# A change to a kernel

A Trainium2 kernel in raw Bass. Each change is traced through the code before it is run; then its result is given, and at the end why.

## The inputs

From the reference program:

~~~python
kernel_name = 'mk_conv_attn_hybrid_d2_conv_nchw128_r2_6cfd5d'
~~~

The reference program's inputs, by name, type and shape:

~~~text
x: float32 [2, 64, 32, 32]
L0_conv_Wq: float32 [64, 64]
L0_conv_bq: float32 [64]
L0_conv_Wk: float32 [64, 64]
L0_conv_bk: float32 [64]
L0_conv_Wv: float32 [64, 64]
L0_conv_bv: float32 [64]
L0_conv_Wo: float32 [64, 64]
L0_conv_bo: float32 [64]
L0_conv_gn_w: float32 [64]
L0_conv_gn_b: float32 [64]
L1_attn_v_matrix: float32 [4, 8, 1, 64, 64]
L1_attn_q_matrix: float32 [4, 8, 1, 64, 64]
L1_ffn_router_w: float32 [64, 8]
L1_ffn_router_b: float32 [8]
L1_ffn_expert_w: float32 [8, 64, 64]
L1_ffn_expert_b: float32 [8, 64]
~~~

## The kernel

This version passes the check below. Parts that the changes do not touch are left out, as marked.

~~~python
from contextlib import ExitStack
from concourse import mybir
ALU = mybir.AluOpType
ACT = mybir.ActivationFunctionType
AX_X = mybir.AxisListType.X
AX_XY = mybir.AxisListType.XY
AX_XYZ = mybir.AxisListType.XYZ
F32 = mybir.dt.float32
F32R = mybir.dt.float32r
BF16 = mybir.dt.bfloat16
U32 = mybir.dt.uint32
P = 128
B = 2
C = 64
N = 1024
H = 8
DH = C // H
NH = 512
HALVES = N // NH
TT = N // P
QB = 256
QT = QB // P
PP = H // 2
BLOCKS = [(b, pp, qh) for b in range(B) for pp in range(PP) for qh in range(HALVES)]
UNITS = TT * len(BLOCKS)
HT = NH // P
VW = 32
VU = 16
V_COLS = VW + VU
LAYERS = 4
NHEAD = 8
E = 8
SCALE = float(DH) ** -0.5
EPS = 1e-5
PARTS = 3
HG = 4
MAX_ROW = 96
SPLIT = 2
OPERAND_LOADS = 10
COMBOS = SPLIT * SPLIT
HEAD_AT = 64
TOP_ROW = COMBOS * DH
HALF_ROWS = 64
SCORE_ROWS = TOP_ROW + SPLIT
CHUNKS = (("q", 0), ("k", 0), ("k", 1), ("q", 1))
BY_POOL_CHUNK = 3
CHUNK_BANKS = (4, 5, 6, 7)
SECOND_BANK = 2
WARM_COLS = 256
SMALL_BANK = 3
FIRST_IDLE = 30
TOGETHER = 2
RUNS = UNITS // TOGETHER
RUNS_OF = TT // TOGETHER
PAIRS_OF = 2 * TOGETHER
PHASE = 3
VALUES_LAG = 4
MAX_BANKS = 4
ROWS_AHEAD = 3
LEAD = TT + 2
CATCH_UP = (0, 1)
V_TILES = {2: (0, 1), 5: (1, 3), 6: (3, 5), 7: (5, 7), 8: (7, 8)}
FILL = 8
DIRECT = 2
NORM_LAG = 3
NORM_GROUPS = ((0, 6), (6, 12))
NORM_AFTER = 5
LAST = len(BLOCKS) - 1
OUT_GROUPS = [(blk, blk + 1) for blk in range(0, LAST - 1, 2)] + [(LAST - 1,), (LAST,)]
OUT_OF = {blk: o for o, blks in enumerate(OUT_GROUPS) for blk in blks}
LAST_OUT = len(OUT_GROUPS) - 1
LATE = LAST_OUT - 2
LATE_BLOCKS = OUT_GROUPS[LATE][0]
ATTN_T_BANKS = (6, 0, 4)
ST_BANKS = (4, 5, 6)
WIDE_BANKS = (0, 4, 2)
WIDE_SMALL = 6
PV_BANK = 7
P_RING = 8
IN_REST = 10
IN_GATES = 12
PROJ_BANKS = (1, 3, 2)
QUARTER = N // P // 4
LN1_ORDER = (2, 3, 0, 1)
PIECES = ((0, 4), (4, 6), (6, 8))
ZT_BANK = 6
YT_BANKS = (0, 1, 2, 3)
GT_BANKS = (4, 5)
GB_BANKS = (0, 1, 2, 3, 4, 5)
MOE_BANKS = (6, 7)
OUT_PIECES = ((0, NH), (NH, NH + QB), (NH + QB, N))
MOE = [(c, b, k) for c in range(2) for k in range(E // 2) for b in range(B)]
BY_POOL = [i for i in range(B, len(MOE) - B) if i % 3 == 2]
BY_DVE = [i for i in range(len(MOE)) if i not in BY_POOL]
SCALED = 6
def conv_attn_hybrid_kernel(nc, x, wqk, sel, wv, wo, cols, bv_row, vt, q_pairs, router, expw, expb, rb_row, consts, cbf, ones, out):
    with ExitStack() as ctx:
        def sb(name, shape, dt=F32):
            return ctx.enter_context(nc.sbuf_tensor(name, shape, dt))
        def sem(name):
            return ctx.enter_context(nc.semaphore(name))
        parts_dram = nc.dram_tensor("parts_scratch", (B, SPLIT, P, N), F32, kind="Internal").ap()
        psum = ctx.enter_context(nc.psum_tensor("psum", [P, 8, 512], F32))
# ... lines 104 to 144 left out
        o_sb = sb("o_sb", [P, 2, QB])
        o_tok = sb("o_tok", [P, len(BLOCKS), HT * 2, DH + 1])
        rden = sb("rden", [P, len(BLOCKS), HT, 2])
        attn = sb("attn", [P, TT, B, C])
        spare_q = early
        y = spare_q[:, 0:2 * N].rearrange("p (t b u c) -> p t b u c", t=TT, b=B, u=2)
        yt2 = spare_q[:, 2 * N:4 * N].rearrange("p (b n) -> p b n", b=B)
        res = spare_q[:, 4 * N:5 * N]
        scaled = spare_q[:, 5 * N:5 * N + SCALED * NH].rearrange("p (i n) -> p i n", n=NH)
        spare = probs[:].rearrange("p u j n -> p (u j n)").rearrange("p (a n) -> p a n", n=N)
# ... lines 155 to 173 left out
        u_l = sb("u_l", [P, C])
        tt_l = sb("tt_l", [P, C])
        tt_f = sb("tt_f", [P, C])
        cen_rw = sb("cen_rw", [P, P + B * E])
        lg, lg2, cand, hot1, hot2, gates, gate_rest = (
            spare[:, 0, i * TT * B * E:(i + 1) * TT * B * E].rearrange("p (a e) -> p a e", e=E) for i in range(7))
        m1 = sb("m1", [P, TT * B])
        m2 = sb("m2", [P, TT * B])
        pick = sb("pick", [P, TT * B])
        dlt = sb("dlt", [P, TT * B])
        ed = sb("ed", [P, TT * B])
        gate1 = sb("gate1", [P, TT * B])
        gate_part = sb("gate_part", [P, TT, P], BF16)
        gate_t = spare[:, 5, 0:N // 2].bitcast(BF16)
        expb_part = sb("expb_part", [P, 3, P], BF16)
        expb_rest = sb("expb_rest", [P, P])
        names = (
            "warm w_rep_zero in_x0 in_x1 in_w in_cols in_eye in_wqk1 in_v in_c in_bv idle_ready eye_rep_ready k_units_ready tops_zero marks_ready w_rep_ready k_rep_ready rep_part_ready fill_ready padded in_fill "
            "eps_ready attn_t_by_act v_middle_zero share_ready halves_zero in_gates maxima_done small_full rep_cols_ready rep_full rep_act rep_dve rep_pool first_row_in ident_r_ready v_out parts0 parts0_in parts1 in_rest zeroed_v v_ready qk_full v_full "
            "slot_full slot_free st_full st_done rden_ready normed late_rows_full late_row_in late_t_full late_normed last_full last_normed attn_t_full attn_t_copied pv_done o_copied out_written pool_chain max_split "
            "dve_chain proj_full crw_full crw_ready mean_ready off_full mean_full neg_mean_ready off_sq_ready var_full centred off_avg_ready "
            "x_shifted t1_ready cen1_full sq1_ready z_ready gram0_full zt_full zt_ready gv_full gv_act gv_dve "
            "m_full w_ready u_full u_ready tt_full tt_ready gram_full gram_ready tt_n_full tt_n_ready tt_cen_full tt_cen_ready cen2_full sq2_ready "
            "y_ready yt_full yt_ready logits_read delta_ready exp2_ready gate_zeroed gate_split gt_full "
            "gt0_ready var_ready root_ready rstd_ready gt1_ready gb_full gb_copied scaled_dve scaled_pool moe_done out_done expb_split").split()
        S = {n: sem(n) for n in names}
        ops_in = [sem(f"ops_in{slot}") for slot in range(B * PP)]
        mrow_in = [sem(f"mrow_in{i}") for i in range(2)]
        parts_out = [sem(f"parts_out{b}") for b in range(B)]
        def max_jobs(g):
            start = LEAD + TOGETHER * (g + sum(e < g for e in CATCH_UP))
            return [v for v in range(start, start + TOGETHER * (1 + (g in CATCH_UP))) if v < UNITS]
        def rep_rows(tile, w, i):
            return tile[:, w, HEAD_AT * i:HEAD_AT * i + TOP_ROW].rearrange("p (r d) -> p r d", d=DH)
        def head_weights(w, i):
            return (wqk_sb[:, 0:1, :].rearrange("p o (d v) -> p o d v", d=DH)[:, :, :, w * H + i]
                    .broadcast_to([P, COMBOS, DH]))
        def head_units(w, i):
            return (ident.rearrange("p (o d v) -> p o d v", o=1, d=DH)[:, :, :, w * H + i]
                    .broadcast_to([P, COMBOS, DH]))
        def max_of(v):
            blk, k = divmod(v, TT)
            return blk, k // 2, 1 - k % 2
        def scores_of(g):
            a, b = TOGETHER * g, TOGETHER * g + 1
            return [(a, 0), (b, 0), (a, 1), (b, 1)] if max_jobs(g) else [(a, 0), (a, 1), (b, 0), (b, 1)]
        def ends_phase(p):
            return p % PHASE == PHASE - 1
        def phase_end_from(p):
            return p + (PHASE - 1 - p) % PHASE
        FIRST_WIDE = min(g for g in range(RUNS) if not max_jobs(g))
        WIDE_PAIR = PAIRS_OF * FIRST_WIDE
# ... lines 226 to 235 left out
        def rows_pair(blk):
            return phase_end_from(PAIRS_OF * (RUNS_OF * blk - ROWS_AHEAD) + PAIRS_OF - 1)
        def output_pair(o):
            return out_done_at[o] + 2 * PHASE
        SECOND_ROWS = phase_end_from(PAIRS_OF * len(CATCH_UP))
        def small_jobs(p):
            jobs = []
            if p == SECOND_ROWS:
                jobs.append(("max_r", 1, 0))
            jobs += [("out_t", o, 0) for o in out_done_at if o < LATE and output_pair(o) == p]
            jobs += [("max_t", blk, 0) for blk in range(DIRECT, LAST) if rows_pair(blk) == p]
            return jobs
        ST_JOBS = [("max_r", 0, 0)]
        for g in range(RUNS):
# ... lines 250 to 255 left out
            if g in CATCH_UP:
                ST_JOBS.append(("qk", CATCH_UP.index(g), 0))
        st_index = {job: q for q, job in enumerate(ST_JOBS)}
        first_wide = min(n for kind, n, _ in ST_JOBS if kind == "unit")
        wide_at = st_index["unit", first_wide, 0]
        def st_banks(q):
            kind, n, _ = ST_JOBS[q]
            if kind == "unit":
                bank = WIDE_BANKS[(n - first_wide) % len(WIDE_BANKS)]
                return (bank, bank + 1)
            return (ST_BANKS[q % len(ST_BANKS)],)
        def st_before(q):
            return max((p for p in range(q) if set(st_banks(p)) & set(st_banks(q))), default=-1)
# ... lines 269 to 272 left out
        def divided_at(blk):
            return [(first, end) for first, end in NORM_GROUPS if end - 1 + NORM_LAG == blk]
        def exp_of(u, h):
            return st_index["unit", u, 0] if u >= first_wide else st_index["scores", u, h]
        block = ctx.enter_context(nc.Block())
        @block.sync
        def _(sp):
# ... lines 280 to 286 left out
            def ones_rows(b):
                sp.wait_ge(S["fill_ready"], 1)
                sp.wait_ge(S["padded"], 2 * (b + 1))
                slots = slice(1, PP) if b == 0 else slice(PP, B * PP)
                for i in range(2):
                    at = HEAD_AT * i + TOP_ROW
                    sp.dma_start(kop[at:at + SPLIT, slots, :].rearrange("p a (c n) -> p (a c) n", n=NH).bitcast(F32),
                                 fill[:, 0:1, :].broadcast_to([SPLIT, HALVES * (slots.stop - slots.start), NH])
                                 ).then_inc(S["in_fill"], 16)
            def store_parts(b):
                sp.wait_ge(S[f"parts{b}"], HALVES)
                for s in range(SPLIT):
                    sp.dma_start(parts_dram[b, s, :, :], part[s][:, b, :]).then_inc(parts_out[b], 16)
            def operands(slot):
                b, pp = divmod(slot, PP)
                sp.wait_ge(parts_out[b], 16 * SPLIT)
                rows = parts_dram[b].rearrange("s (d v) n -> (s d) v n", d=DH)
                for i in range(2):
                    q, k = 2 * pp + i, H + 2 * pp + i
                    for op, v, at, first, size in ((qop, q, 0, 0, 2 * DH), (kop, k, 0, 0, 2 * DH),
                                                   (qop, q, 2 * DH, 0, 2 * DH), (kop, k, 2 * DH, DH, DH),
                                                   (kop, k, 3 * DH, 0, DH)):
                        to = HEAD_AT * i + at
                        sp.dma_start(op[to:to + size, slot, :].bitcast(F32),
                                     rows[first:first + size, v, :]).then_inc(ops_in[slot], 16)
            def max_rows(i):
                b, pp, qh = BLOCKS[i]
                sp.wait_ge(S["st_done"], st_index["max_t", i, 0] + 1)
                for h in range(2):
                    at = HEAD_AT * h + TOP_ROW
                    sp.dma_start(qop[at:at + SPLIT, b * PP + pp, qh * NH:(qh + 1) * NH].bitcast(F32),
                                 max_row[h * SPLIT * HT:(h + 1) * SPLIT * HT, i % 2, :]).then_inc(mrow_in[i % 2], 16)
# ... lines 319 to 332 left out
            operands(5)
            max_rows(6)
            operands(6)
            max_rows(7)
            operands(7)
            for at, source in ((weight_sb[:], consts[:, 6 * P:6 * P + E]), (cen_rw[:, 0:P], consts[:, P:2 * P]),
                               (rw_sb[:], router), (wo_sb[:], wo), (expw_sb[:], expw),
                               (rb_sb[:], rb_row),
                               (eye2_sb[:], consts[:, 6 * P + E:])):
                sp.dma_start(at, source).then_inc(S["in_rest"], 16)
            max_rows(8)
            sp.dma_start(vt_sb[:], vt).then_inc(S["in_rest"], 16)
            max_rows(9)
            sp.dma_start(q_pair[:], q_pairs).then_inc(S["in_rest"], 16)
            sp.wait_ge(S["halves_zero"], 2)
            for b in range(B):
                for part_ in range(3):
                    to, at = b * HALF_ROWS + part_ * E, (part_ * B + b) * E
                    sp.dma_start(expb_sb[to:to + E, :], expb[at:at + E, :]).then_inc(S["in_gates"], 16)
                    sp.dma_start(select[to:to + E, :, :],
                                 cbf[at:at + E, (1 + b * (E // 2)) * P:(1 + (b + 1) * (E // 2)) * P]
                                 .rearrange("p (k n) -> p k n", n=P)).then_inc(S["in_gates"], 16)
            for i in range(10, LAST):
                max_rows(i)
            for n, (first, end) in enumerate(OUT_PIECES):
                sp.wait_ge(S["out_done"], n + 1)
                sp.dma_start(out[:, first:end], res[:, first:end]).then_inc(S["out_written"], 16)
            sp.wait_ge(S["out_written"], 16 * len(OUT_PIECES))
        @block.tensor
        def _(pe):
            pe.wait_ge(S["idle_ready"], 1)
            for _ in range(FIRST_IDLE):
                nc.tensor.matmul(psum[:, ST_BANKS[0], 0:P], idle[:, 0:P], idle[:],
                                 start=True, stop=True, skip_group_check=True)
            def rep_constants():
                pe.wait_ge(S["eye_rep_ready"], 2)
                pe.wait_ge(S["k_units_ready"], 2)
                pe.wait_ge(S["in_cols"], 16)
                for w in range(2):
                    last = nc.tensor.matmul(psum[:, SMALL_BANK, w:w + 1], eye_rep[:, w, :], cols_sb[:, 0:1],
                                            start=True, stop=True, skip_group_check=True)
                last.then_inc(S["small_full"], 1)
            def replicated(i, bank, first, end):
                what, hf = CHUNKS[i]
                nc.tensor.matmul(psum[:, bank, 0:end - first], w_rep[:, int(what == "k"), :],
                                 x_sb[:, hf * NH + first:hf * NH + end], start=True, stop=True).then_inc(S["rep_full"], 1)
            pe.wait_ge(S["w_rep_ready"], 1)
            pe.wait_ge(S["in_x0"], 16)
            replicated(0, CHUNK_BANKS[0], 0, QB)
# ... lines 382 to 388 left out
            def queries_and_keys(b, hf, bank):
                return nc.tensor.matmul(psum[:, bank, :], wqk_sb[:, b, :], x_sb[:, hf * NH:(hf + 1) * NH],
                                        start=True, stop=True)
            def half_queries_and_keys(b, hf, c, bank):
                return nc.tensor.matmul(psum[:, bank, c * QB:(c + 1) * QB], wqk_sb[:, b, :],
                                        x_sb[:, hf * NH + c * QB:hf * NH + (c + 1) * QB], start=True, stop=True,
                                        skip_group_check=True)
            def v_tiles(first, end):
                for t in range(first, end):
                    last = nc.tensor.matmul(psum[:, 6 + t // 4, (t % 4) * P:(t % 4 + 1) * P], x_sb[:, t * P:(t + 1) * P],
                                            wv_sb[:], start=True, stop=True, skip_group_check=True)
                    if t % 4 == 3:
                        last.then_inc(S["v_full"], 1)
# ... lines 402 to 423 left out
            def st_free(job):
                q = st_index[job]
                if st_before(q) >= 0:
                    pe.wait_ge(S["st_done"], st_before(q) + 1)
                return st_banks(q)[0]
# ... lines 429 to 456 left out
            def rows_of_max(blk, bank):
                pe.wait_ge(S["max_split"], blk + 1)
                for t in range(HT):
                    last = nc.tensor.matmul(psum[:, bank, t * P:(t + 1) * P], max_wide[:, t, :], ident_r[:],
                                            start=True, stop=True, skip_group_check=True)
                return last
            def first_rows(blk):
                rows_of_max(blk, st_free(("max_r", blk, 0))).then_inc(S["st_full"], 1)
            def fill(n, bank, at, start):
                for _ in range(n):
                    nc.tensor.matmul(psum[:, bank, at:at + P], idle[:, 0:P], idle[:],
                                     start=start, stop=True, skip_group_check=True)
            def maxima_to_rows(blk):
                pe.wait_ge(S["max_split"], blk + 1)
                bank = st_free(("max_t", blk, 0))
                nc.tensor.transpose(psum[0:SPLIT * 2 * HT, bank, 0:P], max_part[:, blk % 2, :, :, :].rearrange("p h s t -> p (h s t)"),
                                    ident).then_inc(S["st_full"], 1)
            def output_to_tokens(o, bank):
                pe.wait_ge(S["o_copied"], o + 1)
                for q in range(QT):
                    last = nc.tensor.transpose(psum[:, bank, q * P:(q + 1) * P],
                                               o_sb[:, o % 2, q * P:(q + 1) * P], ident)
                return last
            def attn_to_channels(i):
                if i == 0:
                    pe.wait_ge(S["slot_free"], HALVES * UNITS)
                    pe.wait_ge(S["normed"], LATE_BLOCKS)
                    pe.wait_ge(S["late_normed"], LAST_OUT - LATE)
                else:
                    pe.wait_ge(S["last_normed"], 1)
                for q, tile in enumerate(range(*PIECES[i])):
                    last = nc.tensor.transpose(psum[:, ATTN_T_BANKS[i], q * P:(q + 1) * P], attn[:, tile, :, :], ident)
                last.then_inc(S["attn_t_full"], 1)
# ... lines 490 to 515 left out
            def values_until(n):
                while half_units[0] < n:
                    u, first = divmod(half_units[0], 2)
                    end = 2 if first or half_units[0] + 2 <= n else 1
                    values(u, first, end)
                    half_units[0] += end - first
            def small_work(p):
                for kind, n, _ in small_jobs(p):
                    if kind == "max_r":
                        first_rows(n)
                    elif kind == "max_t":
                        maxima_to_rows(n)
                    else:
                        output_to_tokens(n, st_free((kind, n, 0))).then_inc(S["st_full"], 1)
            def after_pair(p):
                if p == SECOND_ROWS:
                    small_work(p)
                if p in values_goal:
                    values_until(values_goal[p])
                if p != SECOND_ROWS:
                    small_work(p)
            def keep_warm(n, bank):
                for _ in range(n):
                    nc.tensor.matmul(psum[:, bank, 0:WARM_COLS], ident_bf, cbf_sb[:, 1:1 + WARM_COLS // P, :],
                                     start=True, stop=True, skip_group_check=True)
# ... lines 541 to 553 left out
            for v in range(LEAD):
# ... lines 555 to 563 left out
                elif v == 6:
                    pe.wait_ge(S["rep_act"], len(CHUNKS) + 1)
                if v in V_TILES:
                    v_tiles(*V_TILES[v])
# ... lines 568 to 608 left out
            def units(first, end):
                for u in range(first, end):
                    for h in range(2):
                        scores(u, h)
            def late_output(o):
                if o == LATE:
                    pe.wait_ge(S["late_row_in"], 2)
                else:
                    pe.wait_ge(S["late_normed"], o - LATE)
                output_to_tokens(o, WIDE_SMALL).then_inc(S["late_t_full"], 1)
# ... lines 619 to 647 left out
            def column(bank, left, right, start, stop):
                return nc.tensor.matmul(psum[:, bank, 0:1], left, right, start=start, stop=stop, skip_group_check=True)
            def subtract_mean(i):
                first, end = PIECES[i]
                n = (end - first) * P
                nc.tensor.matmul(psum[:, PROJ_BANKS[i], 0:n], ident, neg_mean[:].broadcast_to([P, n]),
                                 start=False, stop=True, skip_group_check=True).then_inc(S["centred"], 1)
# ... lines 655 to 675 left out
            def image(b):
                return slice(b * C, (b + 1) * C)
# ... lines 678 to 683 left out
            def tokens_to_channels(first):
                for t in range(first, first + 2):
                    last = nc.tensor.transpose(psum[:, ZT_BANK, (t % 4) * P:(t % 4 + 1) * P], z[:, t, :], ident)
                if t % 4 == 3:
                    last.then_inc(S["zt_full"], 1)
            def by_image(bank, left, right):
                for b in range(B):
                    last = nc.tensor.matmul(psum[image(b), bank, 0:C], left[image(b), :], right[image(b), :],
                                            start=True, stop=True, skip_group_check=True)
                return last
# ... lines 694 to 738 left out
            def residual(c):
                nc.tensor.matmul(psum[:, MOE_BANKS[c], :], ident, t1[:, c * NH:(c + 1) * NH],
                                 start=False, stop=False, skip_group_check=True)
# ... lines 742 to 758 left out
            for c in range(2):
# ... lines 760 to 763 left out
                last.then_inc(S["gt_full"], 1)
            pe.wait_ge(S["gt0_ready"], 1)
            pe.wait_ge(S["expb_split"], 1)
            def gate_bank_free(i):
                if i < len(GB_BANKS) and GB_BANKS[i] in YT_BANKS:
                    pe.wait_ge(S["yt_ready"], YT_BANKS.index(GB_BANKS[i]) + 1)
                if i < len(GB_BANKS) and GB_BANKS[i] == GT_BANKS[1]:
                    pe.wait_ge(S["gt1_ready"], 1)
                if i == len(MOE) // 2:
                    pe.wait_ge(S["gt1_ready"], 1)
                r = i - len(GB_BANKS)
                if r in BY_DVE:
                    pe.wait_ge(S["scaled_dve"], BY_DVE.index(r) + 1)
                elif r >= 0:
                    pe.wait_ge(S["gb_copied"], BY_POOL.index(r) + 1)
            def gates_over_rows(i):
                c, b, k = MOE[i]
                rows = slice(b * HALF_ROWS, (b + 1) * HALF_ROWS)
                nc.tensor.matmul(psum[:, GB_BANKS[i % len(GB_BANKS)], :], select[rows, k, :],
                                 gate_t[rows, c * NH:(c + 1) * NH], start=True, stop=True).then_inc(S["gb_full"], 1)
            def expert_bias(c):
                for s in range(3):
                    nc.tensor.matmul(psum[:, MOE_BANKS[c], :], expb_part[:, s, :],
                                     gate_t[:, c * NH:(c + 1) * NH], start=False, stop=False,
                                     skip_group_check=True)
            def experts(first, end):
                for pair in range(first, end, B):
                    for r in range(pair, pair + B):
                        if r in BY_DVE:
                            pe.wait_ge(S["scaled_dve"], BY_DVE.index(r) + 1)
                        else:
                            pe.wait_ge(S["scaled_pool"], BY_POOL.index(r) + 1)
                    for r in range(pair, pair + B):
                        c, b, k = MOE[r]
                        nc.tensor.matmul(psum[b * C:(b + 1) * C, MOE_BANKS[c], :], expw_sb[:, k, :],
                                         scaled[:, r % SCALED, :], start=False, stop=k == E // 2 - 1,
                                         skip_group_check=True).then_inc(S["moe_done"], 1)
            def broadcasts(first, end):
                for pair in range(first, end, B):
                    for i in range(pair, pair + B):
                        gate_bank_free(i)
                    for i in range(pair, pair + B):
                        gates_over_rows(i)
# ... lines 807 to 816 left out
        def _(pool):
# ... lines 818 to 831 left out
            def pad(b):
                slots = slice(1, PP) if b == 0 else slice(PP, B * PP)
                for n, op in enumerate((qop, kop)):
                    nc.gpsimd.memset(op[:, slots, :].bitcast(U32), 0).then_inc(S["padded"], 1)
                    pool.wait_ge(S["padded"], 2 * b + n + 1)
            pad(0)
            for hf in range(HALVES):
                at = slice(hf * NH, (hf + 1) * NH)
                pool.wait_ge(S["parts0_in"], 2 * (hf + 1))
                nc.gpsimd.tensor_tensor(part[1][:, 0, at].bitcast(F32R), rest[:, 0, at], part[0][:, 0, at],
                                        ALU.subtract).then_inc(S["parts0"], 1)
            pool.wait_ge(S["rep_act"], len(CHUNKS) + 1)
            nc.gpsimd.tensor_tensor(qop[:, 0, NH:], rep_q1, rep_part[:, BY_POOL_CHUNK, :], ALU.add).then_inc(S["rep_pool"], 1)
            chain = [3]
            def link(ins):
                chain[0] += 1
                ins.then_inc(S["pool_chain"], 1)
                pool.wait_ge(S["pool_chain"], chain[0])
            split_done = {}
            def split(first, parts, rest_, last_inc):
                link(nc.gpsimd.tensor_copy(parts[0], first))
                link(nc.gpsimd.tensor_tensor(rest_, first, parts[0], ALU.subtract))
                link(nc.gpsimd.tensor_copy(parts[1], rest_))
                nc.gpsimd.tensor_tensor(parts[2], rest_, parts[1], ALU.subtract).then_inc(S[last_inc], 1)
                split_done[last_inc] = split_done.get(last_inc, 0) + 1
                pool.wait_ge(S[last_inc], split_done[last_inc])
            def normalize(blk):
                b, pp, qh = BLOCKS[blk]
                pool.wait_ge(S["rden_ready"], blk + 1)
                dst = attn[:, qh * HT:(qh + 1) * HT, b, pp * 2 * DH:(pp + 1) * 2 * DH]
                nc.gpsimd.tensor_tensor(dst.rearrange("p t (h d) -> p t h d", h=2),
                                        o_tok[:, blk, :, 0:DH].rearrange("p (t h) d -> p t h d", h=2),
                                        rden[:, blk, :, :].rearrange("p t (h o) -> p t h o", o=1)
                                        .broadcast_to([P, HT, 2, DH]), ALU.mult).then_inc(S["normed"], 1)
# ... lines 866 to 916 left out
            for n, i in enumerate(BY_POOL):
                c, b, k = MOE[i]
                pool.wait_ge(S["gb_copied"], n + 1)
                if i >= SCALED:
                    pool.wait_ge(S["moe_done"], i - SCALED + 1)
                if n == 0:
                    pool.wait_ge(S["yt_ready"], 4)
                nc.gpsimd.tensor_tensor(scaled[:, i % SCALED, :], gate_copy[:, n % 2, :],
                                        yt2[:, b, c * NH:(c + 1) * NH], ALU.mult).then_inc(S["scaled_pool"], 1)
                pool.wait_ge(S["scaled_pool"], n + 1)
        @block.scalar
        def _(act):
# ... lines 929 to 933 left out
            for i in range(2):
                nc.scalar.activation(rep_rows(w_rep, 1, i), head_weights(1, i), ACT.Copy).then_inc(S["k_rep_ready"], 1)
            def first_part(i, bank, first, end):
                what, hf = CHUNKS[i]
                w = int(what == "k")
                nc.scalar.activation(rep_part[:, i, first:end].bitcast(F32R), psum[:, bank, 0:end - first], ACT.Identity,
                                     bias=rep_cols[:, 4 + w:5 + w], scale=rep_cols[:, 2 + w:3 + w]).then_inc(S["rep_act"], 1)
# ... lines 941 to 960 left out
            for hf in range(2):
                act.wait_ge(S["v_full"], hf + 1)
                nc.scalar.activation(v_aug[:, 4 * hf:4 * hf + 4, :, :, VU:VU + DH].rearrange("p t b h d -> p t (b h) d"),
                                     psum[:, 6 + hf, :].rearrange("p (t h d) -> p t h d", t=4, d=DH),
                                     ACT.Copy).then_inc(S["v_out"], 1)
            def copy_output(o):
                act.wait_ge(S["pv_done"], TT * (OUT_GROUPS[o][-1] + 1))
                if o == LAST_OUT:
                    act.wait_ge(S["late_t_full"], 1)
                elif o >= 2:
                    act.wait_ge(S["st_full"], st_index["out_t", o - 2, 0] + 1)
                nc.scalar.activation(o_sb[:, o % 2, :], psum[:, PV_BANK, 0:QB], ACT.Copy).then_inc(S["o_copied"], 1)
            for q, (kind, n, h) in enumerate(ST_JOBS):
                act.wait_ge(S["st_full"], q + 1)
                bank = st_banks(q)[0]
# ... lines 976 to 982 left out
                elif kind == "max_r":
                    b, pp, qh = BLOCKS[n]
                    for i in range(2):
                        at = HEAD_AT * i + TOP_ROW
                        last = nc.scalar.activation(qop[at:at + SPLIT, b * PP + pp, qh * NH:(qh + 1) * NH],
                                                    psum[at:at + SPLIT, bank, :], ACT.Copy)
                        if i == 0:
                            last.then_inc(S["first_row_in"], 1)
                elif kind == "max_t":
                    if n >= DIRECT + 2:
                        act.wait_ge(mrow_in[n % 2], 32 * ((n - DIRECT) // 2))
                    last = nc.scalar.activation(max_row[:, n % 2, :], psum[0:SPLIT * 2 * HT, bank, 0:P], ACT.Copy)
                elif kind == "qk":
                    last = nc.scalar.activation(rest[:, 1, n * NH:(n + 1) * NH], psum[:, bank, :], ACT.Identity,
                                                bias=cols_sb[:, 0:1])
                else:
                    blks = OUT_GROUPS[n]
                    last = nc.scalar.activation(o_tok[:, blks[0]:blks[-1] + 1, :, :].rearrange("p u a d -> p a u d"),
                                                psum[:, bank, 0:QT * P].rearrange("p (a u v) -> p a u v", u=2, v=VU)[:, :, :, 0:DH + 1],
                                                ACT.Copy)
                last.then_inc(S["st_done"], 1)
                if q in copies_behind:
# ... lines 1005 to 1010 left out
            nc.scalar.activation(attn_t[:, first * P:end * P], psum[:, ATTN_T_BANKS[2], 0:(end - first) * P],
                                 ACT.Copy).then_inc(S["attn_t_by_act"], 1)
            act.wait_ge(S["crw_full"], 1)
            nc.scalar.activation(cen_rw[:, P:], psum[:, 6, 0:B * E], ACT.Copy).then_inc(S["crw_ready"], 1)
            def roots(i, n):
                act.wait_ge(S["var_ready"], i)
                nc.scalar.activation(root[:, 0:n], ssq[:, 0:n], ACT.Abs_reciprocal_sqrt, bias=eps_col[:], scale=1.0 / C).then_inc(S["root_ready"], 1)
            act.wait_ge(S["off_full"], 1)
            nc.scalar.activation(off_sq[:], psum[:, 4, 0:1], ACT.Square).then_inc(S["off_sq_ready"], 1)
            act.wait_ge(S["var_full"], 1)
            nc.scalar.activation(root[:, 0:1], psum[:, 5, 0:1], ACT.Abs_reciprocal_sqrt, bias=eps_col[:]).then_inc(S["root_ready"], 1)
            for n, i in enumerate(LN1_ORDER):
                act.wait_ge(S["cen1_full"], n + 1)
                nc.scalar.activation(sq[:, QUARTER * i:QUARTER * (i + 1), :],
# ... lines 1025 to 1027 left out
            for l in range(LAYERS):
                act.wait_ge(S["gv_full"], 2 * l + 1)
                for k in range(0, NHEAD // 2, 2):
                    nc.scalar.activation(gv[:, 0, k:k + 2, :],
                                         psum[:, 7, k * C:(k + 2) * C].rearrange("p (j c) -> p j c", c=C),
                                         ACT.Copy).then_inc(S["gv_act"], 1)
                act.wait_ge(S["tt_full"], l + 1)
                nc.scalar.activation(tt_l[:] if l < LAYERS - 1 else tt_f[:], psum[:, 7, 0:C],
                                     ACT.Copy).then_inc(S["tt_ready"], 1)
                if l < 2:
                    act.wait_ge(S["zt_full"], l + 1)
                    nc.scalar.activation(z_t[:, l * NH:(l + 1) * NH], psum[:, ZT_BANK, :], ACT.Copy).then_inc(S["zt_ready"], 1)
            act.wait_ge(S["tt_n_full"], 1)
            nc.scalar.activation(tt_n[:], psum[:, 0, 0:C], ACT.Copy).then_inc(S["tt_n_ready"], 1)
            for i in range(4):
                act.wait_ge(S["cen2_full"], i + 1)
# ... lines 1044 to 1046 left out
            nc.scalar.activation(warm[:, 1:2], warm[:, 0:1], ACT.Exp).then_inc(S["warm"], 1)
            act.wait_ge(S["logits_read"], 1)
            for t in range(TT):
                if t == TT - 3:
                    act.wait_ge(S["delta_ready"], 1)
                    nc.scalar.activation(ed[:], dlt[:], ACT.Exp).then_inc(S["exp2_ready"], 1)
                for b in range(B):
                    nc.scalar.activation(y[:, t, b, :, :],
                                         cen[:, t:t + 1, b * C:(b + 1) * C].broadcast_to([P, 2, C]), ACT.Copy,
                                         scale=rstd[:, t * B + b:t * B + b + 1]).then_inc(S["y_ready"], 1)
            for i in range(4):
                c, b = divmod(i, 2)
                act.wait_ge(S["yt_full"], i + 1)
                nc.scalar.activation(yt2[:, b, c * NH:(c + 1) * NH], psum[:, YT_BANKS[i], :],
                                     ACT.Copy).then_inc(S["yt_ready"], 1)
            act.wait_ge(S["gt_full"], 2)
            nc.scalar.activation(gate_t[:, NH:], psum[:, GT_BANKS[1], 0:NH // 2].bitcast(BF16),
                                 ACT.Copy).then_inc(S["gt1_ready"], 1)
            for n, i in enumerate(BY_POOL):
                act.wait_ge(S["gb_full"], i + 1)
                if n >= 2:
                    act.wait_ge(S["scaled_pool"], n - 1)
                nc.scalar.activation(gate_copy[:, n % 2, :], psum[:, GB_BANKS[i % len(GB_BANKS)], :],
                                     ACT.Copy).then_inc(S["gb_copied"], 1)
        @block.vector
        def _(dve):
            V = nc.vector
            chain = [0]
            def link(ins):
                chain[0] += 1
                ins.then_inc(S["dve_chain"], 1)
                dve.wait_ge(S["dve_chain"], chain[0])
            V.memset(idle[:].bitcast(U32), 0).then_inc(S["idle_ready"], 1)
            V.memset(warm[:], 0.0).then_inc(S["warm"], 1)
            V.memset(w_rep[:], 0.0).then_inc(S["w_rep_zero"], 1)
            V.memset(fill[:, 0, :], 1.0).then_inc(S["fill_ready"], 1)
            V.memset(tops[:], 0.0).then_inc(S["tops_zero"], 1)
            V.memset(eps_col[:], EPS).then_inc(S["eps_ready"], 1)
            V.memset(v_aug[:, TT // 2:3 * TT // 4, :, :, :], 0.0).then_inc(S["v_middle_zero"], 1)
            dve.wait_ge(S["w_rep_zero"], 1)
            dve.wait_ge(S["in_w"], 16)
            for i in range(2):
                last = V.tensor_copy(rep_rows(w_rep, 0, i), head_weights(0, i))
            last.then_inc(S["w_rep_ready"], 1)
            dve.wait_ge(S["pool_chain"], 1)
            dve.wait_ge(S["in_eye"], 16)
            for i in range(2):
                V.tensor_copy(rep_rows(eye_rep, 1, i), head_units(1, i)).then_inc(S["k_units_ready"], 1)
            by_head = ident.rearrange("p (i a) -> p i a", i=2)
# ... lines 1096 to 1114 left out
            def second_part(i, bank, first, end):
                what, hf = CHUNKS[i]
                w = int(what == "k")
                V.scalar_tensor_tensor(out=(kop if w else qop)[:, 0, hf * NH + first:hf * NH + end],
                                       in0=psum[:, bank, 0:end - first], scalar=rep_cols[:, w:w + 1],
                                       in1=rep_part[:, i, first:end], op0=ALU.add, op1=ALU.add).then_inc(S["rep_dve"], 1)
# ... lines 1121 to 1127 left out
            def denominators(blk):
                for first, end in divided_at(blk):
                    dve.wait_ge(S["st_done"], st_index["out_t", OUT_OF[end - 1], 0] + 1)
                    V.reciprocal(rden[:, first:end, :, :].rearrange("p k t h -> p k (t h)"),
                                 o_tok[:, first:end, :, DH]).then_inc(S["rden_ready"], end - first)
            def both_halves(blk):
                i = blk % 2
                dve.wait_ge(S["slot_free"], HALVES * TT * (blk + 1))
                if blk >= 2:
                    dve.wait_ge(S["max_split"], blk - 1)
                V.tensor_tensor(negmax[:, i, :], half_max[:, i, 0, :], half_max[:, i, 1, :], ALU.min).then_inc(S["maxima_done"], 1)
# ... lines 1139 to 1153 left out
            def late_copy(o):
                dve.wait_ge(S["pv_done"], TT * (OUT_GROUPS[o][-1] + 1))
                dve.wait_ge(S["st_full"], st_index["out_t", o - 2, 0] + 1)
                V.tensor_copy(o_sb[:, o % 2, :], psum[:, PV_BANK, 0:QB]).then_inc(S["o_copied"], 1)
            def divided(out, bank):
                blks = OUT_GROUPS[out]
                o = psum[:, bank, 0:QT * P].rearrange("p (t h u v) -> p t h u v", t=HT, h=2, u=2)
                for place, blk in enumerate(blks):
                    last = V.reciprocal(rden[:, blk, :, :], o[:, :, :, place, DH])
                link(last)
                for place, blk in enumerate(blks):
                    b, pp, qh = BLOCKS[blk]
                    last = V.tensor_tensor(attn[:, qh * HT:(qh + 1) * HT, b, pp * 2 * DH:(pp + 1) * 2 * DH]
# ... lines 1167 to 1170 left out
            def late_normalize(o):
                dve.wait_ge(S["late_t_full"], o - LATE + 1)
                divided(o, WIDE_SMALL).then_inc(S["late_normed"], 1)
# ... lines 1174 to 1181 left out
            late_copy(LATE + 1)
            dve.wait_ge(S["rep_full"], len(CHUNKS) + 1)
            dve.wait_ge(S["qk_full"], HALVES)
            dve.wait_ge(S["v_full"], 2)
# ... lines 1186 to 1188 left out
            def copy_channels(i):
                first, end = PIECES[i]
                dve.wait_ge(S["attn_t_full"], i + 1)
                V.tensor_copy(attn_t[:, first * P:end * P],
                              psum[:, ATTN_T_BANKS[i], 0:(end - first) * P]).then_inc(S["attn_t_copied"], 1)
            def statistics(i):
                first, end = PIECES[i]
                dve.wait_ge(S["proj_full"], i + 1)
                for n in range(first // QT, end // QT):
                    at = n * QB - first * P
                    last = V.bn_stats(bn[:, n, :], psum[:, PROJ_BANKS[i], at:at + QB])
                return last
# ... lines 1201 to 1210 left out
            def reciprocal_roots(norm):
                link(V.tensor_scalar(var_eps[:], ssq[:], -0.5 / C, -0.5 * EPS, ALU.mult, ALU.add))
                dve.wait_ge(S["root_ready"], norm + 1)
                link(V.tensor_tensor(newton[:], root[:], root[:], ALU.mult))
                link(V.tensor_tensor(newton[:], newton[:], var_eps[:], ALU.mult))
                return V.scalar_tensor_tensor(out=rstd[:], in0=newton[:], scalar=1.5, in1=root[:], op0=ALU.add, op1=ALU.mult)
            y0, w, h = root[:, 0:1], newton[:, 0:1], newton[:, 1:2]
            dve.wait_ge(S["root_ready"], 1)
            V.scalar_tensor_tensor(out=w, in0=y0, scalar=-0.5, in1=y0, op0=ALU.mult, op1=ALU.mult).then_inc(S["dve_chain"], 1)
            V.tensor_tensor(h, y0, cols_sb[:, 2:3], ALU.mult).then_inc(S["dve_chain"], 1)
# ... lines 1221 to 1231 left out
            def token_rstd(norm):
                for n, i in enumerate(LN1_ORDER if norm == 1 else range(4)):
                    dve.wait_ge(S[f"sq{norm}_ready"], n + 1)
                    last = V.tensor_reduce(ssq[:, 4 * i:4 * i + 4],
                                           sq[:, QUARTER * i:QUARTER * (i + 1), :].rearrange("p t (b c) -> p (t b) c", b=B),
                                           AX_X, ALU.add)
                last.then_inc(S["var_ready"], 1)
                dve.wait_ge(S["var_ready"], norm)
                return reciprocal_roots(norm)
            link(token_rstd(1))
# ... lines 1242 to 1261 left out
            V.tensor_copy(tt_cen[:], psum[:, 1, 0:P + B * E]).then_inc(S["tt_cen_ready"], 1)
            token_rstd(2).then_inc(S["rstd_ready"], 1)
            dve.wait_ge(S["rstd_ready"], 1)
            G8 = TT * B // 2
            def halves(step):
                for c in range(2):
                    dve.wait_ge(S["dve_chain"], chain[0] - 1)
                    chain[0] += 1
                    step(c).then_inc(S["dve_chain"], 1)
            def of(v, c):
                return v[:, c * G8:(c + 1) * G8]
            def over_e(v, c):
                return of(v, c).rearrange("p (a o) -> p a o", o=1).broadcast_to([P, G8, E])
            def over_tokens(v):
                return v[:].rearrange("p (o e) -> p o e", o=1).broadcast_to([P, G8, E])
# ... lines 1277 to 1283 left out
            def largest_of(logits, largest):
                halves(lambda c: V.tensor_reduce(of(largest, c), of(logits, c), AX_X, ALU.max))
            def weigh_places(logits, largest):
                halves(lambda c: V.tensor_tensor(of(cand, c), of(logits, c), over_e(largest, c), ALU.is_equal))
                halves(lambda c: V.tensor_tensor(of(cand, c), of(cand, c), over_tokens(weight_sb), ALU.mult))
                halves(lambda c: V.tensor_reduce(of(pick, c), of(cand, c), AX_X, ALU.max))
            def one_hot(hot):
                halves(lambda c: V.tensor_tensor(of(hot, c), over_tokens(weight_sb), over_e(pick, c), ALU.is_equal))
# ... lines 1292 to 1309 left out
            dve.wait_ge(S["gate_zeroed"], 1)
            def by_tile(v, c):
                return of(v, c).rearrange("p (t b) e -> p t b e", b=B)
            def gp(s, c):
                return gate_part[:, c * TT // 2:(c + 1) * TT // 2, :].rearrange("p t (b r) -> p t b r", b=B)[:, :, :, s * E:(s + 1) * E]
            halves(lambda c: V.tensor_copy(gp(0, c), by_tile(gates, c)))
            halves(lambda c: V.tensor_tensor(by_tile(gate_rest, c), by_tile(gates, c), gp(0, c), ALU.subtract))
            halves(lambda c: V.tensor_copy(gp(1, c), by_tile(gate_rest, c)))
            for c in range(2):
                dve.wait_ge(S["dve_chain"], chain[0] - 1 + c)
                V.tensor_tensor(gp(2, c), by_tile(gate_rest, c), gp(1, c), ALU.subtract).then_inc(S["gate_split"], 1)
            dve.wait_ge(S["gt_full"], 1)
            V.tensor_copy(gate_t[:, 0:NH], psum[:, GT_BANKS[0], 0:NH // 2].bitcast(BF16)).then_inc(S["gt0_ready"], 1)
            for n, i in enumerate(BY_DVE):
                c, b, k = MOE[i]
                dve.wait_ge(S["gb_full"], i + 1)
                dve.wait_ge(S["yt_ready"], 2 * c + b + 1)
                if i >= SCALED:
                    dve.wait_ge(S["moe_done"], i - SCALED + 1)
                V.tensor_tensor(scaled[:, i % SCALED, :], psum[:, GB_BANKS[i % len(GB_BANKS)], :],
                                yt2[:, b, c * NH:(c + 1) * NH], ALU.mult).then_inc(S["scaled_dve"], 1)
            dve.wait_ge(S["moe_done"], len(MOE) // 2)
            V.tensor_copy(res[:, 0:NH], psum[:, MOE_BANKS[0], :]).then_inc(S["out_done"], 1)
            dve.wait_ge(S["moe_done"], len(MOE))
            for first, end in OUT_PIECES[1:]:
                V.tensor_copy(res[:, first:end], psum[:, MOE_BANKS[1], first - NH:end - NH]).then_inc(S["out_done"], 1)
def kernel(**inputs):
    import numpy as np
    import concourse.bacc as bacc
    from concourse.bass_utils import run_bass_kernel_spmd
    f32 = np.float32
    get = {k.removeprefix("L0_conv_").removeprefix("L1_"): np.asarray(v, f32) for k, v in inputs.items()}
    def diag(a, n=B):
        out = np.zeros((n * a.shape[0], n * a.shape[1]), a.dtype)
        for i in range(n):
            out[i * a.shape[0]:(i + 1) * a.shape[0], i * a.shape[1]:(i + 1) * a.shape[1]] = a
        return out
    x = get["x"].reshape(P, N)
    def by_channel(q, k):
        return np.stack([q, k]).reshape(2, H, DH, -1).transpose(2, 0, 1, 3).reshape(P, -1)
    qk = by_channel(get["Wq"], get["Wk"]).T
    wqk = np.zeros((P, B, P), f32)
    for b in range(B):
        wqk[b * C:(b + 1) * C, b] = qk
    cols = np.stack([by_channel(get["bq"], get["bk"])[:, 0]] + [np.tile(get[n], B) for n in ("bo", "gn_w", "gn_b")], 1)
    bv_row = np.broadcast_to(np.tile(get["bv"], B), (P, P))
    v, q = get["attn_v_matrix"][:, :, 0], get["attn_q_matrix"][:, :, 0]
    by_parity = v.reshape(LAYERS, NHEAD // 2, 2, C, C)
    vt = np.tile(by_parity.transpose(4, 0, 2, 1, 3).reshape(C, LAYERS, 2, NHEAD // 2 * C), (B, 1, 1, 1))
    q_pairs = q.reshape(LAYERS, NHEAD // 2, 2, C, C).transpose(2, 4, 0, 1, 3).reshape(P, LAYERS, NHEAD // 2, C)
# ... lines 1360 to 1362 left out
    expb[:3 * B * E] = np.tile(diag(get["ffn_expert_b"]), (3, 1))
# ... lines 1364 to 1368 left out
    consts = np.concatenate([eye, centre, -avg, avg, diag(np.ones((C, C), f32)), eye * (N * NHEAD),
                             np.broadcast_to(np.arange(E, 0, -1, dtype=f32), (P, E)), np.tile(np.eye(C, dtype=f32), (B, 1))], 1)
# ... lines 1371 to 1388 left out
    for name, a in dict(x=x, wqk=wqk, sel=take.astype(bf), wv=diag(get["Wv"].T.copy()), wo=diag(get["Wo"].T.copy()), cols=cols, bv_row=bv_row, vt=vt,
# ... lines 1390 to 1393 left out
        args.append(nc.dram_tensor(f"in_{name}", a.shape, mybir.dt.from_np(a.dtype), kind="ExternalInput").ap())
    args.append(nc.dram_tensor("out", (P, N), F32, kind="ExternalOutput").ap())
# ... lines 1396 to 1399 left out
~~~

## The check

Each version is built for the chip and then run in the instruction-level simulator with its race detector on. The run must end, and the outputs must be finite and agree with the reference within bounds. A version can fail by a data race, a semaphore race, a deadlock, NaN or inf, wrong values, a read of memory that it has not written, or a refusal by the build. The simulator fills memory that was never written with NaN and refuses most reads of bytes that still belong to an earlier tile. The race detector takes semaphore waits and drains, with what follows from them, as order. Queue order serves between TensorE's matmuls and transposes, except in the row-tile case below; on another engine it does not order a compute instruction's write after an earlier compute instruction's read, whatever the distance. It also counts as data races, when nothing orders them, two engines on one PSUM bank and 32-partition quadrant, reads included; two matmuls from different row tiles of one tiling mode into one bank and quadrant; and two Pool instructions in which different Q7 cores both read or both write the same 16 partitions, the cores being counted from each operand's start partition. A wait on an engine's compute instruction covers its earlier compute instructions. Most reads of SBUF or PSUM bytes last written under another tensor's name are refused, padding included.

## Change 1, to the kernel above

~~~diff
--- before.py
+++ after.py
@@ -195,7 +195,7 @@
             "x_shifted t1_ready cen1_full sq1_ready z_ready gram0_full zt_full zt_ready gv_full gv_act gv_dve "
             "m_full w_ready u_full u_ready tt_full tt_ready gram_full gram_ready tt_n_full tt_n_ready tt_cen_full tt_cen_ready cen2_full sq2_ready "
             "y_ready yt_full yt_ready logits_read delta_ready exp2_ready gate_zeroed gate_split gt_full "
-            "gt0_ready var_ready root_ready rstd_ready gt1_ready gb_full gb_copied scaled_dve scaled_pool moe_done out_done expb_split").split()
+            "gt0_ready var_ready root_ready rstd_ready gt1_ready gb_full gb_copied scaled_dve scaled_pool moe_done out_done out_by_act expb_split").split()
         S = {n: sem(n) for n in names}
         ops_in = [sem(f"ops_in{slot}") for slot in range(B * PP)]
         mrow_in = [sem(f"mrow_in{i}") for i in range(2)]
@@ -354,7 +354,7 @@
                                  .rearrange("p (k n) -> p k n", n=P)).then_inc(S["in_gates"], 16)
             for i in range(10, LAST):
                 max_rows(i)
-            for n, (first, end) in enumerate(OUT_PIECES):
+            for n, (first, end) in enumerate(OUT_PIECES[:2]):
                 sp.wait_ge(S["out_done"], n + 1)
                 sp.dma_start(out[:, first:end], res[:, first:end]).then_inc(S["out_written"], 16)
             sp.wait_ge(S["out_written"], 16 * len(OUT_PIECES))
@@ -1068,6 +1068,12 @@
                     act.wait_ge(S["scaled_pool"], n - 1)
                 nc.scalar.activation(gate_copy[:, n % 2, :], psum[:, GB_BANKS[i % len(GB_BANKS)], :],
                                      ACT.Copy).then_inc(S["gb_copied"], 1)
+            first, end = OUT_PIECES[2]
+            act.wait_ge(S["moe_done"], len(MOE))
+            nc.scalar.activation(res[:, first:end], psum[:, MOE_BANKS[1], first - NH:end - NH],
+                                 ACT.Copy).then_inc(S["out_by_act"], 1)
+            act.wait_ge(S["out_by_act"], 1)
+            nc.scalar.dma_start(out[:, first:end], res[:, first:end]).then_inc(S["out_written"], 16)
         @block.vector
         def _(dve):
             V = nc.vector
@@ -1331,8 +1337,8 @@
             dve.wait_ge(S["moe_done"], len(MOE) // 2)
             V.tensor_copy(res[:, 0:NH], psum[:, MOE_BANKS[0], :]).then_inc(S["out_done"], 1)
             dve.wait_ge(S["moe_done"], len(MOE))
-            for first, end in OUT_PIECES[1:]:
-                V.tensor_copy(res[:, first:end], psum[:, MOE_BANKS[1], first - NH:end - NH]).then_inc(S["out_done"], 1)
+            first, end = OUT_PIECES[1]
+            V.tensor_copy(res[:, first:end], psum[:, MOE_BANKS[1], first - NH:end - NH]).then_inc(S["out_done"], 1)
 def kernel(**inputs):
     import numpy as np
     import concourse.bacc as bacc
~~~

### Trace

1. The diff, hunk by hunk.
- Hunk 1 adds the semaphore `out_by_act`.
- Hunk 2 cuts the SP store loop to `OUT_PIECES[:2]`. It touches `out_done`, `out_written`, `res` and `out`; the final wait `16 * len(OUT_PIECES)` is unchanged.
- Hunk 3 appends to the ScalarE stream: a wait on `moe_done`, a Copy from `psum[:, MOE_BANKS[1], ...]` into `res`, an increment and wait on `out_by_act`, and a DMA of piece 2 that increments `out_written`.
- Hunk 4 cuts the VectorE tail to one copy, piece 1, from `psum[:, MOE_BANKS[1], ...]`, incrementing `out_done`.

2. The constants. `NH = 512`, `QB = 256`, `N = 1024`, so `OUT_PIECES = ((0, 512), (512, 768), (768, 1024))`. `MOE_BANKS = (6, 7)`. `len(MOE) = 2 * 4 * 2 = 16`. `BY_POOL` takes i in `range(2, 14)` with `i % 3 == 2`: 2, 5, 8, 11. `BY_DVE` holds the other twelve: 0, 1, 3, 4, 6, 7, 9, 10, 12, 13, 14, 15.

3. Does the new semaphore fit, and is its wait unambiguous? The list grows by one name. The names string, eight `ops_in`, two `mrow_in` and two `parts_out` come to under 200, against the 256 on the core, of which some are reserved. `out_by_act` has one increment, on the Copy itself, and one wait for 1. Only that increment can meet it.

4. Are the new operands legal? ScalarE reads fp32 from PSUM and writes fp32 to SBUF. The slice is `first - NH:end - NH` = 256:512 of bank 7, shape [128, 256], inside the 512 columns; `res[:, 768:1024]` has the same shape. The DMA runs from SBUF to DRAM, fp32 on both sides, without a cast, issued from the ACT queue, which is one of the two hardware-descriptor queues. It increments by 16. Nothing here breaks a hardware rule.

5. `out_done` after the change. VectorE increments it twice: after the copy of `res[:, 0:NH]` (value 1) and after the copy of `res[:, 512:768]` (value 2). SP runs n = 0: wait for 1, store columns 0:512; n = 1: wait for 2, store 512:768. The third increment and the wait for 3 are removed together, so no wait is left unsatisfied.

6. `out_written`. SP issues two DMAs and ACT one, 3 × 16 = 48. `len(OUT_PIECES)` is still 3, so SP waits for 48. Could a partial sum meet the wait? It asks for the full total and there is no smaller wait among the printed lines, so all three stores must have landed. The ACT store depends on `moe_done` reaching 16, which does not depend on anything after it in the ACT or SP streams; no cycle arises.

7. Bank 7 written before ACT reads it? In `experts`, every matmul into `psum[b * C:(b + 1) * C, MOE_BANKS[c], :]` carries `.then_inc(S["moe_done"], 1)`. Trips r = 0..7 have c = 0 (bank 6); r = 8..15 have c = 1 (bank 7). r = 8 gives value 9, r = 12 gives 13, r = 15 gives 16. `act.wait_ge(S["moe_done"], len(MOE))` waits on the last one and covers the earlier TensorE writes. The calls of `residual`, `expert_bias` and `experts` sit in left-out lines; the VectorE read of these columns that is removed rested on this same wait for 16. The write-to-read order is closed by that wait.

8. The ACT write into `res[:, 768:1024]`. `res = spare_q[:, 4 * N:5 * N]` aliases `early`, whose other uses are partly in left-out lines. The removed VectorE write was behind `moe_done >= 16` plus VectorE's own earlier waits. ACT has the same wait. Matmul r = 15 waited on `scaled_dve` reaching 12, so VectorE work up to the last `scaled` product is ordered before the ACT write. Matmul r = 11 waited on `scaled_pool` reaching 4, which brings in the Pool work. `scaled` starts at column 5120 and `yt2` ends at 4096, so neither overlaps columns 4864:5120 of `spare_q`. The write is disjoint from VectorE's `res[:, 512:768]`. The DMA that reads it follows `act.wait_ge(S["out_by_act"], 1)`, and the bytes are written under the same tensor name. The SBUF and DRAM side holds.

9. Neighbours on ScalarE. The previous instruction is the n = 3 copy, i = 11, from bank `GB_BANKS[11 % 6]` = 5 into `gate_copy[:, 1, :]`. It shares neither bank nor SBUF bytes with the new Copy, so the two need no wait between them.

10. Two engines on bank 7. After the change the tails read:
- VectorE: `dve.wait_ge(S["moe_done"], len(MOE))`, then `V.tensor_copy(res[:, 512:768], psum[:, 7, 0:256])`.
- ScalarE: `act.wait_ge(S["moe_done"], len(MOE))`, then a Copy from `psum[:, 7, 256:512]`.

Both read all 128 partitions, so all four quadrants of bank 7. The columns are disjoint. Does that save them? The Trainium skill, "PSUM — Partial Sum Buffer", states that any two different engines on one bank and quadrant at once raise a collision error, a ScalarE read against a VectorE read included, and whether they touch the same bytes or disjoint columns. The check counts the same pairing as a data race, reads included.

11. Is there an order between the two reads? From VectorE to ScalarE: the VectorE copy increments only `out_done`, and the only waiter on `out_done` is SP. ScalarE's last waits are `gb_full`, `scaled_pool`, `moe_done` and `out_by_act`. `moe_done = 16` is produced by TensorE before either read begins, so it carries nothing about the VectorE copy of piece 1. From ScalarE to VectorE: the Copy increments only `out_by_act`, waited on by ACT itself; the copy of piece 1 is VectorE's last instruction and waits for nothing beyond `moe_done`. SP's wait on `out_done >= 2` leads only to its own DMA and the final wait. Both tails are printed in full up to the reads, so no left-out line stands between the `moe_done` wait and either read. In the passing version both reads of bank 7 were on VectorE alone, and the pairing did not exist. Now one semaphore value releases both engines onto bank 7 with no chain in either direction.

12. The VectorE copy of bank 6, behind `moe_done >= 8`, may also overlap the ACT Copy in time. It is on another bank and writes `res[:, 0:512]`, so it is harmless.

13. Weighing. Steps 3 and 4 find no ground for a refusal by the build. Steps 5 and 6 show matching counts, so no deadlock and no ambiguous wait. Steps 7 to 9 show the data written and ordered before each read. The one fault is that of steps 10 and 11: a ScalarE read and a VectorE read of PSUM bank 7, in all four quadrants, unordered on every schedule. The values would be right in a simulator that ignored bank conflicts. The forecast is a data race of the PSUM bank-conflict kind at the very end of the kernel.

Verdict before the run: it fails with a data race (chance of passing: 3 in 100).

### Result

The version failed with a data race.

~~~text
PsumBankConflict: PSUM bank conflict (core 0): Activation READ(psum) and the earlier DVE READ(psum) both use PSUM bank 7, partitions 0-31, and nothing orders them: the earlier instruction is DVE instruction #422 and engine Activation is only synchronized with DVE instructions through #420.
Prior Instruction I-4628 : DVE TensorCopy wait:S[moe_done]>=16 out=[dt.float32@early_set+4608:[[8192, 128], [1, 256]]] in=[dt.float32@psum_set+3584:[[4096, 128], [1, 256]]]  update:S[out_done]++1
Current Instruction I-3753 : ACT Activation wait:S[moe_done]>=16 out=[dt.float32@early_set+4864:[[8192, 128], [1, 256]]] in=[dt.float32@psum_set+3840:[[4096, 128], [1, 256]], 0, 1, 0] func=ActivationFunctionType.Copy  update:S[out_by_act]++1
~~~

## Trying a fix

Steps 10 and 11 found it: DVE #422, updating `out_done`, is the `OUT_PIECES[1]` copy; Activation, ordered only through #420, reads bank 7 too. A repair can order the reads; `out_done` reaching 2 marks the VectorE copy's completion, so ScalarE can wait for that.

~~~diff
--- before.py
+++ after.py
@@ -1071,4 +1071,5 @@
             first, end = OUT_PIECES[2]
             act.wait_ge(S["moe_done"], len(MOE))
+            act.wait_ge(S["out_done"], 2)
             nc.scalar.activation(res[:, first:end], psum[:, MOE_BANKS[1], first - NH:end - NH],
                                  ACT.Copy).then_inc(S["out_by_act"], 1)
~~~

The second increment of `out_done` sits on the VectorE read of bank 7, so the ScalarE read now follows it. VectorE increments twice and waits for nothing ScalarE does afterwards, so no cycle arises. The stores still total 48 on `out_written`. A remaining risk is an unseen earlier use of `early` under `res[:, 768:1024]`, but the added wait only brings in more VectorE order. A pass is very likely. Chance of passing: 96 in 100.

The patched version passed the check.

The run confirms that the wait on `out_done` reaching 2 removes the conflict, and that the new Copy, its store and the total of 48 pass the check; the patched version was not run on a chip. The patch cures the fault and keeps the Copy and store on ScalarE. It gives up the overlap of the two reads. `dve.wait_ge(S["out_by_act"], 1)` before VectorE's `OUT_PIECES[1]` copy would order them the other way (not run).

## Why change 1 failed

The deciding rule comes from the Trainium skill, "PSUM — Partial Sum Buffer": two engines may not use one bank and 32-partition quadrant at once, read against read and disjoint columns included. In the original kernel both of these reads of bank 7 were on VectorE, so no second engine was involved.

On a chip the result would be at risk when the reads overlap (not run): that page reports status 1004 and says that colliding readers mostly get wrong data.

The trace in hindsight. Steps 10 and 11 decided it, and they hold. Steps 7 to 9 rested in part on left-out lines (the calls of `residual`, `expert_bias` and `experts`, the other uses of `early`, and the definition of `gate_copy`), and step 3 on an estimated semaphore count. The failing run stopped at the conflict, so it did not test the rest of the tail. The patched version ran to the end with the ScalarE write into `res` and its store, which supports steps 3 to 6 and step 8. Step 12's overlap with the bank 6 copy was not tested there: the wait on `out_done` orders that copy before the ScalarE Copy too. No second fault was named.

To carry over. When a PSUM evacuation is split between ScalarE and VectorE, check the bank and quadrant of each read, not the columns. A shared wait on the producer releases both engines together and does not order them against each other.
